# A change to a kernel

A Trainium2 kernel in raw Bass. Each change is traced through the code before it is run; then its result is given, and at the end why.

## The inputs

From the reference program:

~~~python
kernel_name = 'mk_decoder_postln_d2_seqx_r4_229e72'
~~~

The reference program's inputs, by name, type and shape:

~~~text
x: float32 [4, 512, 256]
ctx_1024: float32 [4, 1601, 256]
fside_1xSxS2_0: float32 [1, 512, 1601]
mask_BxS2_if1: int32 [4, 1601]
L0_attn_theta_K: float32 [256, 256]
L0_attn_theta_V: float32 [256, 256]
L0_attn_theta_Q: float32 [256, 256]
L0_attn_W0: float32 [256, 256]
L0_attn_b0: float32 [256]
L0_xattn_W1: float32 [256, 256]
L0_xattn_b1: float32 [256]
L0_xattn_W2: float32 [256, 256]
L0_xattn_b2: float32 [256]
L0_ffn_Wr: float32 [256, 8]
L0_ffn_br: float32 [8]
L0_ffn_Wi: float32 [8, 256, 1024]
L0_ffn_bi: float32 [8, 1024]
L0_ffn_Wg: float32 [8, 256, 1024]
L0_ffn_bg: float32 [8, 1024]
L0_ffn_Wo: float32 [8, 1024, 256]
L0_ffn_bo: float32 [8, 256]
L0_ffn_gamma: float32 [8, 256]
L0_ffn_beta: float32 [8, 256]
L1_attn_w_qkv: float32 [768, 256]
L1_attn_w_out: float32 [256, 256]
L1_xattn_Wq: float32 [256, 256]
L1_xattn_bq: float32 [256]
L1_xattn_Wk: float32 [256, 256]
L1_xattn_bk: float32 [256]
L1_xattn_Wv: float32 [256, 256]
L1_xattn_bv: float32 [256]
L1_xattn_Wo: float32 [256, 256]
L1_xattn_bo: float32 [256]
L1_ffn_ln_gamma: float32 [256]
L1_ffn_ln_beta: float32 [256]
L1_ffn_fc1_q: int32 [256, 1024]
L1_ffn_fc1_scales: float32 [2, 1024]
L1_ffn_fc1_bias: float32 [1024]
L1_ffn_fc2_q: int32 [1024, 256]
L1_ffn_fc2_scales: float32 [8, 256]
L1_ffn_fc2_bias: float32 [256]
~~~

## The kernel

This version passes the check below. Parts that the changes do not touch are left out, as marked.

~~~python
import math
from contextlib import ExitStack
import numpy as np
import concourse.bass as bass
from concourse import mybir
P = 128
B, S, D = 4, 512, 256
T = B * S
NT = T // P
KD = D // P
TPB = S // P
S2 = 1601
NK2 = (S2 + P - 1) // P
F = 1024
NF = F // P
E = 8
# ... lines 17 to 19 left out
F16 = mybir.dt.float16
# ... lines 21 to 26 left out
class Norm:
    def __init__(self, ctx, nc, name, X, eps, side=None):
        self.nc, self.X, self.eps = nc, X, eps
        sb = lambda n, s: ctx.enter_context(nc.sbuf_tensor(f"{name}_{n}", s, F32, side=side))
        sem = lambda n: ctx.enter_context(nc.semaphore(f"{name}_{n}"))
# ... lines 32 to 45 left out
    def statistics(self, dve, c, sum_ready, first=0, per=1):
        for t in range(c * TPB, (c + 1) * TPB):
            dve.wait_ge(sum_ready, first + t // per + 1)
# ... lines 49 to 57 left out
    def inverse_deviation(self, pool, c, tiles=None):
        first, end = tiles or (c * TPB, (c + 1) * TPB)
        g = slice(first, end)
        pool.wait_ge(self.mv_ready, end)
# ... lines 62 to 72 left out
    def normalize_of(self, dve, t):
        self.nc.vector.tensor_scalar(self.X[:, t, :], self.X[:, t, :], self.mv[:, t, 0:1], self.rstd[:, t:t + 1],
                                     ALU.subtract, ALU.mult).then_inc(self.normed, 1)
    def normalize(self, dve, c, out=None):
        out = self.X if out is None else out
        dve.wait_ge(self.rstd_ready, c + 1)
        for t in range(c * TPB, (c + 1) * TPB):
            self.nc.vector.tensor_scalar(out[:, t, :], self.X[:, t, :], self.mv[:, t, 0:1], self.rstd[:, t:t + 1],
                                         ALU.subtract, ALU.mult).then_inc(self.normed, 1)
    def finish(self, dve, sum_ready, first=0, out=None):
# ... lines 83 to 87 left out
def spin(nc, bank, ident, x, n):
    for _ in range(n):
        nc.tensor.matmul(bank, ident, x, start=True, stop=True)
# ... lines 91 to 98 left out
def copy_turned(nc, act, dst, banks, c, turned, copied):
    for h in range(KD):
        act.wait_ge(turned, KD * c + h + 1)
        nc.scalar.activation(dst[:, h, c * S:(c + 1) * S], banks[h][:], ACT.Copy).then_inc(copied, 1)
# ... lines 103 to 108 stand in the diff
    thKT, thQT, thVT = (sb(n, [P, KD, D]) for n in ("thKT", "thQT", "thVT"))
# ... lines 110 to 116 stand in the diff
    GQ = sb("GQ", [P, B * TPB * (TPB + 1) // 2 * P])
    YI = sb("YI", [P, B, S])
    XY = sb("XY", [P, B, 2, TPB * HB])
# ... lines 120 to 125 stand in the diff
    norm = Norm(ctx, nc, "A_norm", X, LN_EPS)
    loaded, small_loaded, x_loaded = sem("loaded"), sem("small_loaded"), sem("x_loaded")
# ... lines 128 to 133 stand in the diff
    acc_ready, rhs_ready, u_ready, u_copied = sem("acc_ready"), sem("rhs_ready"), sem("u_ready"), sem("u_copied")
    out_ready, sum_ready, xb_ready = sem("out_ready"), sem("sum_ready"), sem("xb_ready")
    turned, copied = sem("turned"), sem("copied")
# ... lines 137 to 143 stand in the diff
        order.append((mine, 1 + sum(1 for m, _ in order if m == mine)))
    def wait_copied(eng, n):
        mine, count = order[n]
        eng.wait_ge(act_copied if mine else dve_copied, count)
    last_proj = max(n for n, (k, _) in enumerate(plain) if k in ("KT", "QT"))
# ... lines 149 to 151 left out
    blocks = [(b, i) for i in range(TPB) for b in range(B)]
    def diagonal(b, rows, columns):
        v = GN[:, b * ROW:b * ROW + TPB * (S + P)].rearrange("p (j c) -> p j c", c=S + P)
        return v[halves[rows], :, halves[columns]]
# ... lines 156 to 161 left out
    def full(b, rows, columns):
        return YI[:, b, :].rearrange("p (j c) -> p j c", c=P)[halves[rows], :, halves[columns]]
    with nc.Block() as block:
        @block.sync
# ... lines 166 to 175 stand in the diff
                sp.dma_start(t[:], rows(n)).then_inc(start_loaded, 16)
            sp.dma_start(ident[:], dram["identity"]).then_inc(loaded, 16)
            sp.dma_start(b0[:], dram["L0_attn_b0"].partition_broadcast(P)).then_inc(small_loaded, 16)
            sp.dma_start(masks[:], dram["ttt_masks"]).then_inc(small_loaded, 16)
            sp.dma_start(X[:], dram["x"].rearrange("(t p) d -> p t d", p=P)).then_inc(x_loaded, 16)
            sp.wait_ge(product, last_proj + 1)
            early.sync(sp)
            sp.wait_ge(product, len(plain))
            early.sync_pieces(sp, xcx_ready, len(steps))
        @block.tensor
        def _(pe):
            mm = nc.tensor.matmul
            for n, (kind, w) in enumerate(plain):
# ... lines 189 to 216 stand in the diff
            def masked_product(n):
                m, b = steps[n]
                cx = view(banks[n % 2][:, 0:TPB * HB])
# ... lines 220 to 227 left out
                for j in range(TPB):
                    if n < small_steps:
                        for h, r in enumerate(halves):
# ... lines 231 to 236 left out
            def both_sides(n):
                m, b = steps[n]
                out = banks[2 + b][:].rearrange("p (i j c) -> p i j c", i=2, c=HB)
                product, transposed = view(P1[:, n % 4, :]), view(XY[:, b, 1, :])
# ... lines 241 to 251 left out
                if n in EARLY_AT:
                    early.tensor(pe, banks[6:8], EARLY_AT.index(n))
# ... lines 254 to 260 left out
            def places_of(n):
                b, i = blocks[n]
                return b, i, slice(b * S + i * P, b * S + (i + 1) * P)
            def known(n):
                b, i, tok = places_of(n)
# ... lines 266 to 273 stand in the diff
                    last = mm(acc[:, 0:D], GN[:, b * ROW + j * S + i * P:b * ROW + j * S + (i + 1) * P],
                              U[:, b * TPB + j, :], start=False, stop=(j == i - 1))
                last.then_inc(acc_ready, 1)
            def output(n):
                b, i, tok = places_of(n)
                if n < 2:
                    pe.wait_ge(inverse_ready, n + 3)
# ... lines 281 to 287 stand in the diff
            def solve(n):
                b, i, _ = places_of(n)
# ... lines 290 to 294 left out
                mm(banks[2 + n % 2][:, 0:D], YI[:, b, i * P:(i + 1) * P], R[:, n % 2, :], start=True, stop=True).then_inc(u_ready, 1)
            def output_own(n):
                b, i, _ = places_of(n)
                pe.wait_ge(u_copied, n + 1)
                mm(banks[4 + n % 2][:, 0:D], GQ[:, to_queries(b, i, i):to_queries(b, i, i) + P],
# ... lines 300 to 302 left out
            for n, (b, i) in enumerate(blocks):
# ... lines 304 to 312 left out
            for c in range(B - 2, B):
                turn_group(nc, pe, X, ident[:], banks[6:8], c, norm.normed, copied, turned)
# ... lines 315 to 335 stand in the diff
                act.wait_ge(cleared, 1)
                act.wait_ge(inv_ready, small_steps - B + b + 1)
                for h, r in enumerate(halves):
                    nc.scalar.activation(full(b, h, h), view(XY[:, b, 1, :])[r], ACT.Copy).then_inc(blocks_placed, 1)
            for n, (m, b) in enumerate(steps):
# ... lines 341 to 344 left out
                nc.scalar.activation(P1[r, n % 4, :], banks[n % 2][r, 0:TPB * HB], ACT.Copy).then_inc(cx_copied, 1)
                if n > small_steps:
                    place_blocks(b - 1)
                if n - 1 in EARLY_AT:
                    early.scalar(act, banks[6:8], EARLY_AT.index(n - 1))
            place_blocks(B - 1)
            for n, (b, i) in enumerate(blocks):
                act.wait_ge(u_ready, n + 1)
                nc.scalar.activation(U[:, b * TPB + i, :], banks[2 + n % 2][:, 0:D], ACT.Copy).then_inc(u_copied, 1)
# ... lines 354 to 356 left out
            for c in range(B - 2, B):
                copy_turned(nc, act, XT, banks[6:8], c, turned, copied)
# ... lines 359 to 366 stand in the diff
                for q, m in enumerate((LEVELS - 1, 0)):
                    x = view(XY[:, b, q, :])
                    tt(x, view(G64[:, b, :]), four(m), ALU.mult).then_inc(start_tmp, 1)
                    pool.wait_ge(start_tmp, 2 * b + q + 1)
                    tt(x, x, four(LEVELS), ALU.add).then_inc(start_ready, 1)
            for b in range(B - 1):
                start(b)
            for n in range(small_steps):
# ... lines 375 to 379 left out
                tt(view(CT[:, n % 4, :]), view(G64[:, b, :]), four(m), ALU.mult).then_inc(mask_ready, 1)
                if n in PIECES_AT:
                    early.piece(pool, *divmod(PIECES_AT.index(n), 3))
# ... lines 383 to 388 left out
                    early.scale_bias(pool)
            for c in range(2, B):
# ... lines 391 to 396 stand in the diff
                if (kind, w) == ("M1", 0):
                    dve.wait_ge(start_loaded, 64)
                    dve.wait_ge(small_loaded, 32)
                    dve.wait_ge(x_loaded, 16)
                dve.wait_ge(product, n + 1)
# ... lines 402 to 418 stand in the diff
                    nc.vector.tensor_tensor(X[:, t, :], X[:, t, :], b0[:], ALU.add).then_inc(xb_ready, 1)
                    if ("GK", w) in CONTEXT_AT:
                        early.context_low(dve, CONTEXT_AT.index(("GK", w)))
                if kind == "GQ" and w[1] == TPB - 1:
                    b = w[0]
                    wait_copied(dve, n - 1)
                    for h, r in enumerate(halves):
                        nc.vector.tensor_copy(view(G64[:, b, :])[r], diagonal(b, h, h)).then_inc(packed, 1)
            for n, (m, b) in enumerate(steps):
                bank = banks[2 + b]
                if n < small_steps:
                    dve.wait_ge(xcx_ready, n + 1)
                    both = XY[:, b].rearrange("p i c -> p (i c)")
                    nc.vector.tensor_tensor(both, both, bank[:], ALU.add).then_inc(inv_ready, 1)
# ... lines 433 to 435 left out
                nc.vector.tensor_copy(full(b, 0, 1), view(bank[:, TPB * HB:])[halves[0]]).then_inc(inverse_ready, 1)
# ... lines 437 to 449 left out
            def right_side(n):
# ... lines 451 to 453 left out
                nc.vector.tensor_tensor(R[:, n % 2, :], banks[n % 2][:, 0:D], b0[:], ALU.add).then_inc(rhs_ready, 1)
# ... lines 455 to 480 left out
W_SCALE = 16.0
# ... lines 482 to 512 left out
    last = S2 // KEY_CHUNK - 1
    return c * KEY_CHUNK, S2 - last * KEY_CHUNK if c == last else KEY_CHUNK
class Early:
    def __init__(self, ctx, nc, dram):
        self.nc, self.dram = nc, dram
        sb = lambda n, s, dt=F32: ctx.enter_context(nc.sbuf_tensor(f"early_{n}", s, dt))
        sem = lambda n: ctx.enter_context(nc.semaphore(f"early_{n}"))
        self.G, self.g = sb("G", [P, KD, D]), sb("g", [P, KD])
        self.ctxT, self.bias, self.more = sb("ctxT", [P, 2, S2]), sb("bias", [P, S2]), sb("more", [P, 2, S2])
# ... lines 522 to 525 left out
        self.product, self.copied, self.bias_scaled = sem("product"), sem("copied"), sem("bias_scaled")
# ... lines 527 to 532 left out
    def sync(self, sp):
# ... lines 534 to 540 left out
        sp.dma_start(self.bias[:], dram["fside"][0:P]).then_inc(self.bias_loaded, 16)
# ... lines 542 to 561 left out
    def tensor(self, pe, banks, kind):
# ... lines 563 to 566 left out
        for h in range(2):
# ... lines 568 to 571 left out
            last.then_inc(self.product, 1)
    def scalar(self, act, banks, kind):
        a = self.nc.scalar.activation
        q = Q_SCALE * float(D) ** -0.5
        for h in range(2):
            act.wait_ge(self.product, 2 * kind + h + 1)
# ... lines 578 to 586 left out
    def context_high(self, act, k):
        act.wait_ge(self.ctx_loaded, 16 * KD)
        self.nc.scalar.activation(self.T_parts[:, 0, k, :], self.ctxT[:, k, :], ACT.Copy, scale=C_SCALE).then_inc(self.T_high, 1)
    def context_low(self, dve, k):
        dve.wait_ge(self.T_high, k + 1)
        self.nc.vector.scalar_tensor_tensor(self.T_parts[:, 1, k, :], self.ctxT[:, k, :], C_SCALE, self.T_parts[:, 0, k, :],
                                            ALU.mult, ALU.subtract).then_inc(self.T_low, 1)
# ... lines 594 to 599 left out
    def queries_high(self, act, banks):
        for m in range(KD):
            act.wait_ge(self.asked, m + 1)
            self.nc.scalar.activation(self.q_parts[:, 0, m, :], banks[m][:], ACT.Identity, bias=self.g[:, m:m + 1]).then_inc(self.q_high, 1)
    def queries_low(self, dve, banks):
        for m in range(KD):
            dve.wait_ge(self.q_high, m + 1)
            self.nc.vector.scalar_tensor_tensor(self.q_parts[:, 1, m, :], banks[m][:], self.g[:, m:m + 1], self.q_parts[:, 0, m, :],
                                                ALU.add, ALU.subtract).then_inc(self.q_low, 1)
    def scale_bias(self, pool):
        pool.wait_ge(self.bias_loaded, 16)
        self.nc.gpsimd.tensor_scalar(self.bias[:], self.bias[:], S_SCALE, 0.0, ALU.mult, ALU.add).then_inc(self.bias_scaled, 1)
    def piece(self, pool, n, step):
# ... lines 613 to 621 left out
        else:
            pool.wait_ge(self.high, n + 1)
            g.tensor_tensor(self.parts[:, 1, :], self.w, self.parts[:, 0, :], ALU.subtract).then_inc(self.low, 1)
class Route:
    def __init__(self, ctx, nc, dram, XT):
        self.nc, self.dram, self.XT = nc, dram, XT
        sb = lambda n, s, dt=F32: ctx.enter_context(nc.sbuf_tensor(f"route_{n}", s, dt, side="right"))
        sem = lambda n: ctx.enter_context(nc.semaphore(f"route_{n}"))
# ... lines 630 to 639 left out
    def tensor(self, pe, c, out, tiles=range(TPB)):
        if c == 0:
            pe.wait_ge(self.loaded, 48)
        for t in tiles:
            at = (c * TPB + t) * P
# ... lines 645 to 647 left out
    def vector(self, dve, c, out, nth=None, first=0, end=TPB):
        v, u, nth, tiles = self.nc.vector, c % 2, c if nth is None else nth, range(first, end)
        dve.wait_ge(self.routed, nth + 1)
        v.tensor_tensor(self.logits[:, u, first:end], out[:, first * E:end * E].rearrange("p (t e) -> p t e", e=E),
                        self.br[:].rearrange("p (a e) -> p a e", a=1).broadcast_to([P, end - first, E]), ALU.add).then_inc(self.logits_ready, 1)
# ... lines 653 to 665 left out
        self.first = len(self.jobs)
# ... lines 667 to 679 left out
        self.index = {job: j for j, job in enumerate(self.jobs)}
# ... lines 681 to 687 left out
def phase_cross0(nc, ctx, dram, X, XT, ident, early, route):
    sb = lambda n, s, dt=F32: ctx.enter_context(nc.sbuf_tensor(f"B_{n}", s, dt))
    sem = lambda n: ctx.enter_context(nc.semaphore(f"B_{n}"))
# ... lines 691 to 693 left out
    bias = sb("bias", [P, TPB - 1, S2])
# ... lines 695 to 701 left out
    ring = [ctx.enter_context(nc.psum_tensor(f"B_ring{i}", [P, S], F32)) for i in range(3)]
# ... lines 703 to 729 left out
        return sum(kind in "qp" for kind, _, _ in uses[:r])
    def highs(r):
        return sum(kind in "qpx" for kind, _, _ in uses[:r])
# ... lines 733 to 749 left out
        _, b, i = job
# ... lines 751 to 757 left out
    with nc.Block() as block:
# ... lines 759 to 806 left out
        def _(pe):
            mm = nc.tensor.matmul
# ... lines 809 to 838 left out
            def turn_probs(n, g):
                r = use[("p", n, g)]
                ring_free(r)
                for q, kt in enumerate(groups[g]):
                    rows = key_rows(kt)
# ... lines 844 to 853 left out
            def attend(n):
# ... lines 855 to 862 left out
                for kt in range(NK2):
                    rows = key_rows(kt)
# ... lines 865 to 909 left out
        def prob_group(n, g, a):
            k0, k1 = groups[g][0], groups[g][-1] + 1
            r = key_rows(k1 - 1) if k1 - k0 == 1 else P
            bank = ring[use[("p", n, g)] % 3]
# ... lines 914 to 1101 left out
class Carried:
    def __init__(self, ctx, nc, dram):
        self.dram = dram
        self.y_rows = nc.dram_tensor("y_rows", (PAIRS * P + COLS * P, D), F32, kind="Internal").ap()
# ... lines 1106 to 1108 left out
        sb = lambda n, s, dt=F32: ctx.enter_context(nc.sbuf_tensor(f"carried_{n}", s, dt, side="right"))
# ... lines 1110 to 1118 left out
def phase_moe(nc, ctx, held, dram, X, XT, ident, gathered, carried, route):
    sb = lambda n, s, dt=F32: ctx.enter_context(nc.sbuf_tensor(f"C_{n}", s, dt))
    ps = lambda n, s: ctx.enter_context(nc.psum_tensor(f"C_{n}", s, F32))
    sem = lambda n: held.enter_context(nc.semaphore(f"C_{n}"))
# ... lines 1123 to 1129 left out
    bias = sb("bias", [P, E, 2 * NF])
# ... lines 1131 to 1133 left out
    upto, before = sb("upto", [P, E * NT]), sb("before", [P, E * NT])
# ... lines 1135 to 1138 left out
    at, at_k = sb("at", [P, E, NT]), sb("at_k", [P, 2, E, NT])
# ... lines 1140 to 1154 left out
    R = sb("R", [P, 2, 2, D])
# ... lines 1156 to 1161 left out
    xT_ps = ps("xT", [P, KD, SLOTS])
# ... lines 1163 to 1181 left out
    with nc.Block(no_gpsimd_drain=True) as block:
# ... lines 1183 to 1202 left out
        def _(pe):
            mm = nc.tensor.matmul
# ... lines 1205 to 1227 left out
            def first(s, j):
# ... lines 1229 to 1255 left out
            for s in range(TILES + 1):
                at = round_x_after(s)
# ... lines 1258 to 1272 left out
        def _(act):
# ... lines 1274 to 1283 left out
            def gates(s, j):
# ... lines 1285 to 1291 left out
                nc.scalar.activation(gelu[:, pair % 2, i, 0:w], y_ps[n % Y_BANKS][:, 0, 0:w], ACT.Gelu, bias=b_cols[:, u, j:j + 1],
                                     scale=1.0 / W_SCALE).then_inc(gelu_ready, 1)
                nc.scalar.activation(gate[:, pair % 2, i, 0:w], y_ps[n % Y_BANKS][:, 1, 0:w], ACT.Tanh, bias=b_cols[:, u, NF + j:NF + j + 1],
                                     scale=0.5 / W_SCALE).then_inc(gate_ready, 1)
# ... lines 1296 to 1366 left out
        def _(dve):
# ... lines 1368 to 1502 left out
            def scale(s, q):
# ... lines 1504 to 1538 left out
STACK = 3 * DH
# ... lines 1540 to 1546 left out
HALF = P // 2
GROUPS = UNITS // STRIPS
SPLIT_SLOTS = 4
class HeadPlaces:
# ... lines 1551 to 1554 left out
        self.R = STACK + extra
        sb = lambda n, s, dt=F32: ctx.enter_context(nc.sbuf_tensor(f"{name}_{n}", s, dt))
# ... lines 1557 to 1565 left out
    def load_consts(self, sp):
        k_const, q_const = self.consts
        for a in range(2):
            at = a * HALF + STACK + (0 if self.causal else 1)
# ... lines 1570 to 1573 left out
        for sem, count in self.stored:
# ... lines 1575 to 1583 left out
class Heads:
    def __init__(self, ctx, nc, name, n_keys, places, V, ATT, idents, tri, ahead, behind, order, start=None):
        self.nc, self.n_keys, self.causal, self.start = nc, n_keys, places.causal, start
        self.places, self.KS, self.QS, self.slots, self.R = places, places.KS, places.QS, places.slots, places.R
# ... lines 1588 to 1603 left out
        sb = lambda n, s, dt=F32: ctx.enter_context(nc.sbuf_tensor(f"{name}_{n}", s, dt))
        ps = lambda n, s, dt=F32: ctx.enter_context(nc.psum_tensor(f"{name}_{n}", s, dt))
        sem = lambda n: ctx.enter_context(nc.semaphore(f"{name}_{n}"))
# ... lines 1607 to 1628 left out
        s, m, v, rows, token = 0, self.n_max + self.ahead, -self.behind, 1, 0
# ... lines 1630 to 1681 left out
        last = max(k for k in range(self.n_scores) if k % self.ring == i)
# ... lines 1683 to 1688 left out
    def load_rows(self, sp, g):
# ... lines 1690 to 1692 left out
        for a in range(2):
            at = a * HALF + self.R
# ... lines 1695 to 1702 left out
    def maxima_of(self, pe, n, m):
# ... lines 1704 to 1709 left out
        bank, k0 = self.max_ps[n % 2], c * (self.cw - 1)
# ... lines 1711 to 1735 left out
    def scores_of(self, pe, s):
        g, first, w = self.op_parts(s)
# ... lines 1738 to 1742 left out
        for i in range(first, first + w):
            (kt, r), u = self.tiles[i // STRIPS], i % STRIPS
            p, a = divmod(u, 2)
            rows = slice(a * HALF, a * HALF + self.R + 2)
# ... lines 1747 to 1750 left out
    def bias_scores(self, pe, s):
        g, first, w = self.op_parts(s)
# ... lines 1753 to 1774 left out
        for kind, k in self.walk():
# ... lines 1776 to 1805 left out
        before = self.tiles_before(g, i + w - 1)
# ... lines 1807 to 1811 left out
        self.nc.scalar.activation(dst, src, ACT.Exp, scale=1.0 / SCORE).then_inc(self.exp_done, 1)
    def scalar(self, act):
        for kind, k in self.walk():
# ... lines 1815 to 1853 left out
        for kind, k in self.walk():
# ... lines 1855 to 1864 left out
    def __init__(self, ctx, nc, name, X, XT, ATT, ident, WoT, bias, side=None):
        self.nc, self.X, self.XT, self.ATT, self.ident, self.WoT, self.bias, self.name = nc, X, XT, ATT, ident, WoT, bias, name
        sem = lambda n: ctx.enter_context(nc.semaphore(f"{name}_{n}"))
        sb = lambda n, shape: ctx.enter_context(nc.sbuf_tensor(f"{name}_{n}", shape, F32, side=side))
# ... lines 1869 to 1962 left out
        sem = lambda n: ctx.enter_context(nc.semaphore(f"W_{n}"))
# ... lines 1964 to 2003 left out
        sb = lambda n, s, dt=F32: ctx.enter_context(nc.sbuf_tensor(f"F_{n}", s, dt, side="right"))
        sem = lambda n: ctx.enter_context(nc.semaphore(f"F_{n}"))
        self.nc, self.dram, self.X, self.XT, self.ATT, self.ident, self.weights = nc, dram, X, XT, ATT, ident, weights
        self.after = OutProjection(ctx, nc, "Eo", X, XT, ATT, ident, dram["cross_WoT"], (dram["bo"], dram["bv"]), "right")
# ... lines 2008 to 2013 left out
        self.after.turn_ps = [banks[0][:, h, :] for h in range(KD)]
        self.after.out_ps = [banks[1][:, i, :].rearrange("p (q d) -> p q d", d=D) for i in range(2)]
# ... lines 2016 to 2056 left out
        v, after = self.nc.vector, self.after
# ... lines 2058 to 2092 left out
        after, norm_in = self.after, self.norm_in
# ... lines 2094 to 2134 left out
def phase_self(nc, ctx, dram, X, XT, ident, ATT, carried, loaded):
    qd, kd = (nc.dram_tensor(f"D_{n}", (3, UNITS, DH, S), F16, kind="Internal").ap() for n in ("qd", "kd"))
# ... lines 2137 to 2142 left out
    with ExitStack() as own:
        sb = lambda n, s, dt=F32: own.enter_context(nc.sbuf_tensor(f"D_{n}", s, dt))
        sem = lambda n: own.enter_context(nc.semaphore(f"D_{n}"))
# ... lines 2146 to 2150 left out
        banks = [own.enter_context(nc.psum_tensor(f"D_bank{i}", [P, S], F32)) for i in range(SPLIT_SLOTS)]
# ... lines 2152 to 2157 left out
        product, high_ready, low_ready = (sems(n, SPLIT_SLOTS) for n in ("product", "high_ready", "low_ready"))
# ... lines 2159 to 2163 left out
        with nc.Block(no_gpsimd_drain=True) as block:
            @block.sync
            def _(sp):
# ... lines 2167 to 2170 left out
                for b in range(1, B):
                    for k in range(2):
                        rows = carried.y_rows[(k * NT + b * TPB) * P:(k * NT + (b + 1) * TPB) * P]
# ... lines 2174 to 2183 left out
            def _(pe):
                mm = nc.tensor.matmul
# ... lines 2186 to 2215 left out
            def _(act):
# ... lines 2217 to 2221 left out
                def copy_value(b, n):
                    t = b * TPB + n
                    act.wait_ge(v_product, t + 1)
                    nc.scalar.activation(V[:, n, b * H * VW:(b + 1) * H * VW].rearrange("p (h v) -> p h v", v=VW)[:, :, 0:DH],
                                         v_ps[t % 2][:].rearrange("p (h d) -> p h d", d=DH), ACT.Copy,
                                         scale=1.0 / W_SCALE).then_inc(v_copied, 1)
# ... lines 2228 to 2251 left out
            def _(dve):
# ... lines 2253 to 2267 left out
                def rest_x(b):
                    for h in range(KD):
                        at = slice(b * S, (b + 1) * S)
# ... lines 2271 to 2303 left out
def phase_cross1(nc, ctx, last, dram, X, XT, ident, ATT, weight_parts, loaded, weights_moved):
    qd = nc.dram_tensor("E_qd", (2 * 3, UNITS, DH // 2, S), F16, kind="Internal").ap()
    kd = nc.dram_tensor("E_kd", (2 * 3, UNITS, DH // 2, S2), F16, kind="Internal").ap()
# ... lines 2307 to 2327 left out
    with ExitStack() as own:
        sb = lambda n, s, dt=F32: own.enter_context(nc.sbuf_tensor(f"E_{n}", s, dt))
        sem = lambda n: own.enter_context(nc.semaphore(f"E_{n}"))
# ... lines 2331 to 2342 left out
        after = OutProjection(own, nc, "Do", X, XT, ATT, ident, dram["self_WoT"], None)
# ... lines 2344 to 2349 left out
        product, rotated, summed, kept, high_ready, low_ready = (sem(n) for n in ("product", "rotated", "summed", "kept", "high_ready", "low_ready"))
# ... lines 2351 to 2361 left out
        def first_sync(sp):
            def load_context(n):
# ... lines 2364 to 2366 left out
                at = slice(2 * KD * c0, 2 * KD * (c0 + w))
# ... lines 2368 to 2387 left out
            def store(p):
# ... lines 2389 to 2393 left out
                dst, first, last = (qd, slice(2, 6), slice(0, 2)) if n is None else (kd, slice(0, 4), slice(4, 6))
# ... lines 2395 to 2406 left out
        def first_tensor(pe):
            mm = nc.tensor.matmul
# ... lines 2409 to 2421 left out
            def key(n):
                pe.wait_ge(ctx_loaded[n % RING], 16 * (n // RING + 1))
                project(key_at[n])
                for i in ops_of[n]:
# ... lines 2426 to 2430 left out
                    for q, kt in enumerate(kts):
                        r, at = key_rows(kt), kt * P
# ... lines 2433 to 2495 left out
        def first_gpsimd(pool):
            tt = nc.gpsimd.tensor_tensor
# ... lines 2498 to 2524 left out
        def first_vector(dve):
# ... lines 2526 to 2535 left out
            for n in range(ITEMS):
                b, kn, c0, w = part_of(n)
                bias = bq if kn is None else bk
# ... lines 2539 to 2612 left out
def phase_last(nc, ctx, dram, X, XT, ident, ATT, weight_parts, out, start):
    sb = lambda n, s, dt=F32: ctx.enter_context(nc.sbuf_tensor(f"F_{n}", s, dt))
    ps = lambda n, s: ctx.enter_context(nc.psum_tensor(f"F_{n}", s, F32))
    sem = lambda n: ctx.enter_context(nc.semaphore(f"F_{n}"))
# ... lines 2617 to 2620 left out
    after, norm_in, gamma, beta, HT, HT_parts = start.after, start.norm_in, start.gamma, start.beta, start.HT, start.HT_parts
# ... lines 2622 to 2631 left out
    with nc.Block() as block:
# ... lines 2633 to 2643 left out
        def _(pe):
            mm = nc.tensor.matmul
# ... lines 2646 to 2693 left out
        def _(act):
            def turn(c):
                for h in range(KD):
# ... lines 2697 to 2699 left out
                    nc.scalar.activation(HT[:, c % 2, h, :], turn_ps[h][:], ACT.Identity,
                                         bias=beta[:, h:h + 1], scale=gamma[:, h:h + 1]).then_inc(copied, 1)
                act.wait_ge(copied, KD * (c + 1))
                nc.scalar.copy(HT_parts[:, c, 0], HT[:, c % 2]).then_inc(ht_high, 1)
            def sigmoid(n):
# ... lines 2705 to 2707 left out
                nc.scalar.activation(sig[:, n % 2, :], y1_ps[n % 2][:], ACT.Sigmoid, bias=b1[:, n % NF:n % NF + 1]).then_inc(sig_ready, 1)
# ... lines 2709 to 2730 left out
        def _(pool):
            tt = nc.gpsimd.tensor_tensor
            def low(n):
                c, j = divmod(n, NF)
                pool.wait_ge(hidden_high, n + 1)
                tt(hidden_parts[:, c % 2, 1, j, :], hidden[:, n % 4, :], hidden_parts[:, c % 2, 0, j, :], ALU.subtract).then_inc(hidden_low, 1)
# ... lines 2737 to 2810 left out
            norm_out.normalize(dve, B - 1)
def lay_out(a, columns):
    x = a["x"].reshape(T, D)
# ... lines 2814 to 2820 stand in the diff
    self_q_rows = stacks([(block == t) * SCORE for t in range(CAUSAL)], S, 4)
    self_k_rows = stacks([(block > t) * -10000.0 for t in range(CAUSAL)] + [np.full(S, SCORE)] * 2, S, 4)
    cross_q_rows, cross_k_rows = stacks([np.full(S, MASK)], S, 3), stacks([np.full(S2, SCORE)] * 2, S2, 3)
    pairs = np.concatenate([np.arange(0, D, 2), np.arange(1, D, 2)])
    inv_freq = (1.0 / 10000.0 ** (np.arange(0, DH, 2, dtype=np.float32) / np.float32(DH))).astype(np.float32)
    angle = (np.arange(S2, dtype=np.float32)[None, :] * np.concatenate([inv_freq, inv_freq])[:, None]).astype(np.float64)
    even, odd = np.tile(angle[0::2], (H, 1)), np.tile(angle[1::2], (H, 1))
    rotary = (np.stack([np.cos(even), -np.sin(even), np.cos(odd), np.sin(odd)], axis=1) / E_SCALE).astype(np.float32)
    slots = np.arange(COLS)[None, :] * P + np.arange(P)[:, None]
    parts = {"steps": np.concatenate([np.arange(STEPS) * SLOTS, np.arange(STEPS) * SLOTS + P]),
             "tiles": np.concatenate([np.arange(WIDE), np.arange(NARROW)]),
             "part": np.arange(P)[:, None], "spare": PAIRS * P + slots}
    moe_table = np.concatenate([np.broadcast_to(parts[n], (P, w.stop - w.start)) for n, w in TABLE.items()], axis=1).astype(np.float32)
    moe_lists = np.tile(np.concatenate([np.repeat(np.arange(P), GROUP), np.repeat(np.arange(COLS), GROUP), np.arange(PAIRS) + 1]), (P, 1)).astype(np.float16)
    moe_prefix = np.stack([i < j, np.ones((P, P), bool)], axis=1).astype(np.float16)
    laid = {
# ... lines 2837 to 2841 left out
        "moe_lanes": np.tile(np.arange(E), (P, 1)).astype(np.float32), "moe_table": moe_table, "moe_lists": moe_lists, "moe_prefix": moe_prefix,
# ... lines 2843 to 2845 left out
        "expert_tail": np.tile(np.stack([a["L0_ffn_bo"], a["L0_ffn_gamma"], a["L0_ffn_beta"]], axis=1), (P, 1, 1, 1)),
# ... lines 2847 to 2875 left out
        XT = ctx.enter_context(nc.sbuf_tensor("XT", [P, KD, T], F32))
# ... lines 2877 to 2927 left out
~~~

## The check

Each version is built for the chip and then run in the instruction-level simulator with its race detector on. The run must end, and the outputs must be finite and agree with the reference within bounds. A version can fail by a data race, a semaphore race, a deadlock, NaN or inf, wrong values, a read of memory that it has not written, or a refusal by the build. The simulator fills memory that was never written with NaN and refuses most reads of bytes that still belong to an earlier tile.

## Change 1, to the kernel above

~~~diff
--- before.py
+++ after.py
@@ -103,6 +103,8 @@
 LEVELS = 7
 HB = P // 2
 ETA = 0.01 * 2.0 / D
+T_SCALE = 16.0
+G_SCALE = T_SCALE * T_SCALE
 def phase_ttt(nc, ctx, dram, X, XT, ident, early):
     sb = lambda n, s, dt=F32: ctx.enter_context(nc.sbuf_tensor(f"A_{n}", s, dt))
     sem = lambda n: ctx.enter_context(nc.semaphore(f"A_{n}"))
@@ -110,7 +112,7 @@
     thK, thQ, W0T = (sb(n, [P, KD, D]) for n in ("thK", "thQ", "W0T"))
     b0 = sb("b0", [P, D])
     masks = sb("masks", [P, (LEVELS + 1) * HB + P])
-    M1, M2 = sb("M1", [P, KD, D]), sb("M2", [P, KD, D])
+    M_parts = sb("M_parts", [P, 2, 2, KD, D], F16)
     KT, QT = sb("KT", [P, KD, T]), sb("QT", [P, KD, T])
     ROW = TPB * S
     GN = sb("GN", [P, B * ROW + S])
@@ -120,6 +122,13 @@
     early_flat = early.more[:].rearrange("p s w -> p (s w)")
     G64, CT, P1 = (early_flat[:, i * 4 * TPB * HB:(i + 1) * 4 * TPB * HB].rearrange("p (b c) -> p b c", b=4) for i in range(3))
     R = sb("R", [P, 2, D])
+    M1 = R
+    tokens = GN[:, 0:KD * T].rearrange("p (k t) -> p k t", k=KD)
+    thetas = [GN[:, KD * T + i * KD * D:KD * T + (i + 1) * KD * D] for i in range(2)]
+    def token_half(a, k, b, first=0, end=S):
+        return XT[:, k, b * S:(b + 1) * S].bitcast(F16)[:, a * S + first:a * S + end]
+    def theta_half(i, a):
+        return (thKT, thQT)[i][:].rearrange("p k d -> p (k d)").bitcast(F16)[:, a * KD * D:(a + 1) * KD * D]
     U = KT[:, :, :].rearrange("p k t -> p (k t)").rearrange("p (n d) -> p n d", d=D)
     banks = [ctx.enter_context(nc.psum_tensor(f"A_bank{i}", [P, S], F32)) for i in range(8)]
     early.places(thKT[:], thQT[:], sb("small", [P, 3 * KD])[:], thK[:], QT[:])
@@ -128,6 +137,8 @@
     proj_loaded, start_loaded, xT_loaded = [sem(f"proj_loaded{i}") for i in range(2)], sem("start_loaded"), [sem(f"xT_loaded{b}") for b in range(B)]
     product, act_copied, dve_copied = sem("product"), sem("act_copied"), sem("dve_copied")
     packed, cleared = sem("packed"), sem("cleared")
+    token_high, token_low, theta_high, theta_low = sem("token_high"), sem("token_low"), sem("theta_high"), sem("theta_low")
+    first_low, both_high, m2_high, m1_high, m1_low = sem("first_low"), sem("both_high"), sem("m2_high"), sem("m1_high"), sem("m1_low")
     mask_ready, start_tmp, start_ready = sem("mask_ready"), sem("start_tmp"), sem("start_ready")
     cx_ready, cx_copied = sem("cx_ready"), sem("cx_copied")
     xcx_ready, inv_ready, inverse_ready, blocks_placed = sem("xcx_ready"), sem("inv_ready"), sem("inverse_ready"), sem("blocks_placed")
@@ -137,7 +148,12 @@
     plain = [(w, (h, b)) for b in range(B) for w in ("KT", "QT") for h in range(KD)]
     plain += [("M2", h) for h in range(KD)] + [("M1", h) for h in range(KD)]
     plain += [(w, (b, j)) for b in range(B) for j in range(TPB) for w in ("GK", "GQ")]
-    by_act = {"M2", "KT", "GK"}
+    by_act = {"GK"}
+    PRODUCTS = ((0, 0), (0, 1), (1, 0))
+    projected = [n for n, (k, _) in enumerate(plain) if k in ("KT", "QT")]
+    parts_of = {"KT": KT, "QT": QT}
+    def half_of(kind, k, a, first, end):
+        return parts_of[kind][:, k, :].bitcast(F16)[:, a * T + first:a * T + end]
     order = []
     for kind, _ in plain:
         mine = kind in by_act
@@ -166,10 +182,10 @@
         def _(sp):
             rows = lambda n: dram[n].rearrange("(k p) d -> p k d", p=P)
             def load_tokens(b):
-                sp.dma_start(XT[:, :, b * S:(b + 1) * S], rows("xT")[:, :, b * S:(b + 1) * S]).then_inc(xT_loaded[b], 16)
-            sp.dma_start(thKT[:], rows("thKT")).then_inc(proj_loaded[0], 16)
+                sp.dma_start(tokens[:, :, b * S:(b + 1) * S], rows("xT")[:, :, b * S:(b + 1) * S]).then_inc(xT_loaded[b], 16)
+            sp.dma_start(thetas[0].rearrange("p (k d) -> p k d", d=D), rows("thKT")).then_inc(proj_loaded[0], 16)
             load_tokens(0)
-            sp.dma_start(thQT[:], rows("thQT")).then_inc(proj_loaded[1], 16)
+            sp.dma_start(thetas[1].rearrange("p (k d) -> p k d", d=D), rows("thQT")).then_inc(proj_loaded[1], 16)
             for b in range(1, B):
                 load_tokens(b)
             for t, n in ((thQ, "L0_attn_theta_Q"), (thK, "L0_attn_theta_K"), (W0T, "W0T"), (thVT, "thVT")):
@@ -189,28 +205,30 @@
                 bank = banks[n % 8]
                 if n >= 8:
                     wait_copied(pe, n - 8)
-                if kind in ("KT", "QT") and w[0] == 0:
-                    if w[1] == 0:
-                        pe.wait_ge(proj_loaded[0 if kind == "KT" else 1], 16)
-                    pe.wait_ge(xT_loaded[w[1]], 16)
+                if kind in ("KT", "QT") and w[0] == 0 and w[1] == 0:
+                    pe.wait_ge(theta_low, 1 if kind == "KT" else 2)
                 if (kind, w) == ("M2", 0):
                     pe.wait_ge(start_loaded, 64)
                 if kind in ("GK", "GQ") and w == (0, 0) and kind == "GK":
                     wait_copied(pe, last_proj)
-                    wait_copied(pe, last_proj - 1)
                 for k in range(KD):
                     if kind in ("M1", "M2"):
-                        lhsT, rhs, o = (thK if kind == "M1" else thQ)[:, k, w * P:(w + 1) * P], W0T[:, k, :], bank[:, 0:D]
-                    elif kind in ("KT", "QT"):
-                        h, b = w
-                        lhsT, rhs, o = (thKT if kind == "KT" else thQT)[:, k, h * P:(h + 1) * P], XT[:, k, b * S:(b + 1) * S], bank[:]
-                    else:
-                        b, j = w
-                        at = b * S + j * P
-                        lhsT = KT[:, k, at:at + P]
-                        rhs = (KT if kind == "GK" else QT)[:, k, at:(b + 1) * S]
-                        o = bank[:, j * P:S]
-                    last = mm(o, lhsT, rhs, start=(k == 0), stop=(k == KD - 1))
+                        last = mm(bank[:, 0:D], (thK if kind == "M1" else thQ)[:, k, w * P:(w + 1) * P], W0T[:, k, :],
+                                  start=(k == 0), stop=(k == KD - 1))
+                        continue
+                    if kind == "KT" and w[0] == 0:
+                        pe.wait_ge(token_low if w[1] else first_low, KD * max(w[1] - 1, 0) + k + 1)
+                    for i, (x, y) in enumerate(PRODUCTS):
+                        if kind in ("KT", "QT"):
+                            h, b = w
+                            lhsT = theta_half(0 if kind == "KT" else 1, x)[:, k * D + h * P:k * D + (h + 1) * P]
+                            rhs, o = token_half(y, k, b), bank[:]
+                        else:
+                            b, j = w
+                            at = b * S + j * P
+                            lhsT = half_of("KT", k, x, at, at + P)
+                            rhs, o = half_of("KT" if kind == "GK" else "QT", k, y, at, (b + 1) * S), bank[:, j * P:S]
+                        last = mm(o, lhsT, rhs, start=(k == 0 and i == 0), stop=(k == KD - 1 and i == 2))
                 last.then_inc(product, 1)
             for n in range(len(plain) - 8, len(plain)):
                 wait_copied(pe, n)
@@ -266,8 +284,12 @@
                 acc = banks[n % 2]
                 if n >= 2:
                     pe.wait_ge(rhs_ready, n - 1)
+                if n == 0:
+                    pe.wait_ge(m1_low, KD)
                 for k in range(KD):
-                    last = mm(acc[:, 0:D], XT[:, k, tok], M1[:, k, :], start=(k == 0), stop=(i == 0 and k == KD - 1))
+                    for q, (x, y) in enumerate(PRODUCTS):
+                        last = mm(acc[:, 0:D], token_half(x, k, b, i * P, (i + 1) * P), M_parts[:, 0, y, k, :], start=(k == 0 and q == 0),
+                                  stop=(i == 0 and k == KD - 1 and q == 2))
                 if i > 0:
                     pe.wait_ge(u_copied, (i - 1) * B + b + 1)
                 for j in range(i):
@@ -281,7 +303,8 @@
                 else:
                     pe.wait_ge(sum_ready, n - 1)
                 for k in range(KD):
-                    mm(banks[4 + n % 2][:, 0:D], XT[:, k, tok], M2[:, k, :], start=(k == 0), stop=False)
+                    for q, (x, y) in enumerate(PRODUCTS):
+                        mm(banks[4 + n % 2][:, 0:D], token_half(x, k, b, i * P, (i + 1) * P), M_parts[:, 1, y, k, :], start=(k == 0 and q == 0), stop=False)
                 for j in range(i):
                     mm(banks[4 + n % 2][:, 0:D], GQ[:, to_queries(b, j, i):to_queries(b, j, i) + P],
                        U[:, b * TPB + j, :], start=False, stop=False)
@@ -315,21 +338,41 @@
             spin(nc, banks[2][:], ident[:], XT[:, 0, 0:S], 1)
         @block.scalar
         def _(act):
+            def tokens_high(b):
+                act.wait_ge(xT_loaded[b], 16)
+                for k in range(KD):
+                    nc.scalar.activation(token_half(0, k, b), tokens[:, k, b * S:(b + 1) * S], ACT.Copy).then_inc(token_high, 1)
+            def thetas_high(i):
+                act.wait_ge(proj_loaded[i], 16)
+                nc.scalar.activation(theta_half(i, 0), thetas[i], ACT.Copy,
+                                     scale=T_SCALE).then_inc(theta_high, 1)
+            thetas_high(0)
+            tokens_high(0)
+            thetas_high(1)
+            tokens_high(1)
             for n, (kind, w) in enumerate(plain):
+                bank = banks[n % 8]
+                if kind in ("KT", "QT"):
+                    h, b = w
+                    act.wait_ge(product, n + 1)
+                    nc.scalar.activation(half_of(kind, h, 0, b * S, (b + 1) * S), bank[:], ACT.Copy).then_inc(both_high, 1)
+                    if (kind, h) == ("KT", 0) and 1 <= b < B - 1:
+                        tokens_high(b + 1)
+                    continue
+                if kind == "M2":
+                    act.wait_ge(product, n + 1)
+                    nc.scalar.activation(M_parts[:, 1, 0, w, :], bank[:, 0:D], ACT.Copy).then_inc(m2_high, 1)
+                    continue
+                if kind == "M1":
+                    wait_copied(act, n)
+                    nc.scalar.activation(M_parts[:, 0, 0, w, :], M1[:, w, :], ACT.Copy).then_inc(m1_high, 1)
+                    continue
                 if kind not in by_act:
                     continue
                 act.wait_ge(product, n + 1)
-                bank = banks[n % 8]
-                if kind == "M2":
-                    o = nc.scalar.activation(M2[:, w, :], bank[:, 0:D], ACT.Copy)
-                elif kind == "KT":
-                    h, b = w
-                    o = nc.scalar.activation(KT[:, h, b * S:(b + 1) * S], bank[:], ACT.Copy)
-                else:
-                    b, j = w
-                    o = nc.scalar.activation(GN[:, b * ROW + j * (S + P):b * ROW + (j + 1) * S], bank[:, j * P:S],
-                                             ACT.Copy, bias=-ETA, scale=-ETA)
-                o.then_inc(act_copied, 1)
+                b, j = w
+                nc.scalar.activation(GN[:, b * ROW + j * (S + P):b * ROW + (j + 1) * S], bank[:, j * P:S],
+                                     ACT.Copy, bias=-ETA, scale=-ETA / G_SCALE).then_inc(act_copied, 1)
                 if (kind, w) in CONTEXT_AT:
                     early.context_high(act, CONTEXT_AT.index((kind, w)))
             def place_blocks(b):
@@ -359,8 +402,15 @@
         @block.gpsimd
         def _(pool):
             norm.setup(pool)
+            tt = nc.gpsimd.tensor_tensor
+            for b in range(1, B):
+                for k in range(KD):
+                    pool.wait_ge(token_high, KD * b + k + 1)
+                    tt(token_half(1, k, b), tokens[:, k, b * S:(b + 1) * S], token_half(0, k, b), ALU.subtract).then_inc(token_low, 1)
+            for h in range(KD):
+                pool.wait_ge(m1_high, h + 1)
+                tt(M_parts[:, 0, 1, h, :], M1[:, h, :], M_parts[:, 0, 0, h, :], ALU.subtract).then_inc(m1_low, 1)
             pool.wait_ge(small_loaded, 32)
-            tt = nc.gpsimd.tensor_tensor
             nc.gpsimd.memset(YI[:].rearrange("p b s -> p (b s)"), 0.0).then_inc(cleared, 1)
             def start(b):
                 pool.wait_ge(packed, 2 * (b + 1))
@@ -391,6 +441,14 @@
                 norm.inverse_deviation(pool, c)
         @block.vector
         def _(dve):
+            def thetas_low(i):
+                dve.wait_ge(theta_high, i + 1)
+                nc.vector.scalar_tensor_tensor(theta_half(i, 1), thetas[i], T_SCALE, theta_half(i, 0), ALU.mult, ALU.subtract).then_inc(theta_low, 1)
+            thetas_low(0)
+            for k in range(KD):
+                dve.wait_ge(token_high, k + 1)
+                nc.vector.tensor_tensor(token_half(1, k, 0), tokens[:, k, 0:S], token_half(0, k, 0), ALU.subtract).then_inc(first_low, 1)
+            thetas_low(1)
             for n, (kind, w) in enumerate(plain):
                 if kind in by_act:
                     continue
@@ -402,17 +460,22 @@
                 bank = banks[n % 8]
                 if kind == "M1":
                     o = nc.vector.tensor_tensor(M1[:, w, :], bank[:, 0:D], thVT[:, w, :], ALU.subtract)
-                elif kind == "QT":
+                elif kind == "M2":
+                    dve.wait_ge(m2_high, w + 1)
+                    o = nc.vector.tensor_tensor(M_parts[:, 1, 1, w, :], bank[:, 0:D], M_parts[:, 1, 0, w, :], ALU.subtract)
+                elif kind in ("KT", "QT"):
                     h, b = w
-                    o = nc.vector.tensor_copy(QT[:, h, b * S:(b + 1) * S], bank[:])
+                    at = (b * S, (b + 1) * S)
+                    dve.wait_ge(both_high, projected.index(n) + 1)
+                    o = nc.vector.tensor_tensor(half_of(kind, h, 1, *at), bank[:], half_of(kind, h, 0, *at), ALU.subtract)
                 else:
                     b, j = w
                     at = to_queries(b, j, j)
-                    o = nc.vector.scalar_tensor_tensor(GQ[:, at:at + P], bank[:, j * P:(j + 1) * P], 1.0,
+                    o = nc.vector.scalar_tensor_tensor(GQ[:, at:at + P], bank[:, j * P:(j + 1) * P], G_SCALE,
                                                        masks[:, (LEVELS + 1) * HB:], ALU.add, ALU.mult)
                     if j < TPB - 1:
                         o = nc.vector.tensor_scalar(GQ[:, at + P:at + S - j * P], bank[:, (j + 1) * P:S],
-                                                    1.0, -ETA, ALU.add, ALU.mult)
+                                                    G_SCALE, -ETA / G_SCALE, ALU.add, ALU.mult)
                 o.then_inc(dve_copied, 1)
                 if kind == "GQ":
                     t = w[0] * TPB + w[1]
@@ -2814,7 +2877,7 @@
     i, j = np.meshgrid(np.arange(P), np.arange(P))
     quadrant = [((i >> m + 1) == (j >> m + 1)) & ((i >> m) % 2 == 1) & ((j >> m) % 2 == 0) for m in range(LEVELS - 1)]
     blocks = [np.tile(x[0:HB, 0:HB], (2, 1)) for x in quadrant + [quadrant[0].T, i == j]]
-    ttt_masks = np.concatenate([q.astype(np.float32) for q in blocks] + [np.where(j <= i, -ETA, 0.0).astype(np.float32)], axis=1)
+    ttt_masks = np.concatenate([q.astype(np.float32) for q in blocks] + [np.where(j <= i, -ETA / G_SCALE, 0.0).astype(np.float32)], axis=1)
     causal_tri = np.where(np.stack([i > j, j > i], axis=1), -10000.0, 0.0).astype(np.float16)
     block = np.arange(S) // P
     stacks = lambda rows, n, slots: np.repeat(np.array(rows, np.float16).reshape(-1, 1, n), 2 * slots, axis=1)
~~~

### Trace

1. Hunks in order.
 - Constants `T_SCALE = 16.0`, `G_SCALE = 256`.
 - `M1, M2` (2 x 2 x 256 x 4 = 4096 bytes) are replaced by `M_parts` F16 (2·2·2·256·2 = 4096 bytes).
 - `M1 = R`. `tokens` and `thetas` are views of GN. `token_half` views XT, `theta_half` views thKT/thQT, `half_of` views KT/QT.
 - Nine new semaphores. `by_act = {"GK"}`.
 - SP loads xT and the thetas into GN.
 - PE runs three F16 products per k and has new waits. `known` and `output` read `token_half` and `M_parts`.
 - ACT makes high halves. Pool makes low halves of tokens 1..3 and of M1. DVE makes the other low halves and uses the G_SCALE arithmetic.
 - The causal mask becomes `-ETA / G_SCALE`.

2. Bounds. GN has 4·2048 + 512 = 8704 columns. `tokens` takes 0..4095 and `thetas` takes 4096..4607 and 4608..5119, so all fit. `token_half` bitcasts 512 fp32 columns to 1024 F16, high 0..511 and low 512..1023, within batch b's own bytes of XT. `half_of` bitcasts 2048 fp32 to 4096 F16, low at 2048..4095. `theta_half` covers 1024 F16 as 0..511 and 512..1023. `R` is [P, 2, 256], which matches `M1[:, w, :]` for w = 0, 1. SBUF growth is zero.

3. Start of the run. ACT: `proj_loaded[0]`, theta_high 1; `xT_loaded[0]`, token_high 1, 2; theta_high 2; token_high 3, 4. DVE: theta_high ≥ 1 gives theta_low 1; token_high ≥ 1, 2 gives first_low 1, 2; theta_high ≥ 2 gives theta_low 2. PE for KT (0,0) waits theta_low ≥ 1, then `first_low` ≥ 1 and ≥ 2. Each low write follows a wait on its high write, so both halves are written and ordered before PE reads. The DMA bytes reach DVE through ACT's completed instruction, which itself waited on the DMA's full 16.

4. Can the batch order deadlock? Pool for b = 1 waits token_high ≥ 3, 4; b = 2 waits 5, 6; b = 3 waits 7, 8. ACT issues `tokens_high(b + 1)` after KT h = 0 of b = 1 and b = 2. That needs product of KT (0,1), which needs token_low 1, 2, already supplied from `tokens_high(1)`. KT (0,2) needs token_low 3, 4; KT (0,3) needs 5, 6. Every edge points backward; no cycle.

5. Copy counts. `plain` has 16 KT/QT, M2 at 16 and 17, M1 at 18 and 19, then GK/GQ. With `by_act` reduced, n = 0..19 all count in dve_copied as 1..20, and DVE gives one increment to each. ACT uses both_high 1..16 in plain order; DVE waits `projected.index(n) + 1`. At n = 8 PE waits dve_copied ≥ 1: DVE has finished bank 0 and it had waited for ACT's read. ACT and DVE therefore never read one bank together, and PE does not write under either. For M2, `m2_high` ≥ w + 1 does the same. For M1 only DVE reads the bank; ACT reads SBUF after dve_copied ≥ 19 or 20.

6. The removed `wait_copied(pe, last_proj - 1)`: n = 14 and n = 15 are both QT, which DVE copied before the change too. Now last_proj = 15 gives dve_copied ≥ 16, covering all lows, and each low waited on its high. The earlier wait is contained in it.

7. GN reuse. ACT's GK (0,0) writes columns 0..511, which are tokens. Are Pool and DVE finished reading? PE waited token_low ≥ 6, first_low ≥ 2 and theta_low ≥ 2 before KT/QT ended; ACT waits `product` of GK. All reads, the thetas under batch 2's GN region included, are ordered before these writes. ACT's own token reads complete before the token_high increments that the low halves wait for.

8. R reuse. `right_side(n)` writes R. Its waiting lines are left out, but it reads acc from `known(n)`. PE in `known(0)` waits `m1_low` ≥ 2, so Pool's reads of M1 and, through m1_high, ACT's reads are complete before the first acc is produced. The same wait covers both M1 halves of `M_parts`. The M2 halves are covered by the end-of-plain waits, whose dve_copied counts exceed 18.

9. Pool's moved prologue: it waits m1_high, which needs ACT after dve_copied 19, which needs DVE's M1 after start_loaded, small_loaded and x_loaded. None needs `cleared`, which `place_blocks` waits for later on ACT. No cycle. The moved `tt` is defined before its uses.

10. thKT, thQT and QT are given to `early`. SP waits product ≥ 16 before `early.sync`, and PE's theta reads are all in n ≤ 15. QT is read until the last GQ, and `early.sync_pieces` waits `len(plain)`. Those bodies are mostly unprinted, yet the last reader of each region stays at the same product as before.

11. XT reuse. `copy_turned` writes fp32 over batch c after `turned`, which needs that batch normalised and so its `known` and `output` matmuls complete. The final `spin` reads `XT[:, 0, 0:S]` as fp32. Would F16 pairs make NaN there? A fp32 exponent of all ones requires an upper F16 exponent of all ones, which finite F16 values never have.

12. Legality. PE operands are F16 on both sides, output fp32 in PSUM. The mixed subtraction on Pool has the form of `piece`: fp32 minus F16 into `parts`. The DVE form matches `context_low`. DVE reads at most one PSUM tensor per instruction. The accumulation group starts at k = 0, q = 0 only; later fp32 matmuls use start=False in the same bank, whose bits remain set on those columns.

13. Values. K and Q each carry 16, so banks carry 256·KK for GK and 256·KQ for GQ. GK: -ETA·bank/256 - ETA = -ETA(1 + KK). GQ off-diagonal: (bank + 256)(-ETA/256) = -ETA(1 + KQ). Diagonal: the mask holds -ETA/256 with (bank + 256), equal. `known` and `output` use unscaled tokens and unscaled M halves, as before. Dropping low·low costs about 2^-22 relative. F16 range is ample if K is of order one, since 16·K stays far below 65504; the drawn magnitudes are not printed.

14. Weighing. No ordering or value fault was found. The riskiest new access is the overwrite of GN tokens and thetas by GK results; PE's `token_low`, `first_low` and `theta_low` waits ahead of `product` close it. The remaining risk is precision ahead of expert routing and the omitted `early` lines. Forecast: the version passes.

Verdict before the run: it passes the check (chance of passing: 84 in 100).

### Result

The version passed the check. It also gave the right result on a Trainium2 chip.

## Why change 1 passed

A near version failed with a semaphore race:

~~~text
SemaphoreRace: Pool (I-1752) increments semaphore 165:A_token_low from 2 to 3 and is not ordered after PE (I-108)'s wait for it >= 1, which can be met by DVE (I-1911) (incremented it to 1) and also by this update: on hardware the wait may pass after either.
~~~

From that version to this one:

~~~diff
--- before.py
+++ after.py
@@ -139,5 +139,5 @@
     packed, cleared = sem("packed"), sem("cleared")
     token_high, token_low, theta_high, theta_low = sem("token_high"), sem("token_low"), sem("theta_high"), sem("theta_low")
-    both_high, m2_high, m1_high, m1_low = sem("both_high"), sem("m2_high"), sem("m1_high"), sem("m1_low")
+    first_low, both_high, m2_high, m1_high, m1_low = sem("first_low"), sem("both_high"), sem("m2_high"), sem("m1_high"), sem("m1_low")
     mask_ready, start_tmp, start_ready = sem("mask_ready"), sem("start_tmp"), sem("start_ready")
     cx_ready, cx_copied = sem("cx_ready"), sem("cx_copied")
@@ -218,5 +218,5 @@
                         continue
                     if kind == "KT" and w[0] == 0:
-                        pe.wait_ge(token_low, KD * w[1] + k + 1)
+                        pe.wait_ge(token_low if w[1] else first_low, KD * max(w[1] - 1, 0) + k + 1)
                     for i, (x, y) in enumerate(PRODUCTS):
                         if kind in ("KT", "QT"):
@@ -448,5 +448,5 @@
             for k in range(KD):
                 dve.wait_ge(token_high, k + 1)
-                nc.vector.tensor_tensor(token_half(1, k, 0), tokens[:, k, 0:S], token_half(0, k, 0), ALU.subtract).then_inc(token_low, 1)
+                nc.vector.tensor_tensor(token_half(1, k, 0), tokens[:, k, 0:S], token_half(0, k, 0), ALU.subtract).then_inc(first_low, 1)
             thetas_low(1)
             for n, (kind, w) in enumerate(plain):
~~~

The fragile place is the pair of low-half producers. DVE subtracts batch 0 and Pool subtracts batches 1 to 3. Pool's first subtraction waits only `pool.wait_ge(token_high, KD * b + k + 1)`, that is ≥ 3. ACT supplies this through `tokens_high(1)` without needing any PE product.

In the near version both engines incremented `token_low`, and PE's first wait was ≥ 1. The message names that wait, DVE's increment to 1 and Pool's increment from 2 to 3. Nothing held Pool back until the wait had passed, or until DVE had made the increment that the wait counts. If Pool had come first, PE could have read `token_half(1, 0, 0)` before DVE wrote it; that order was not run.

Here DVE increments `first_low` and Pool alone increments `token_low`. PE selects with `pe.wait_ge(token_low if w[1] else first_low, KD * max(w[1] - 1, 0) + k + 1)`: `first_low` ≥ 1, 2 for batch 0, then `token_low` ≥ 1, 2, then 3, 4, then 5, 6. Each count now has one producer, which increments in its own program order, so a value identifies the subtraction that finished.

The deciding rule, that a wait must not be satisfiable by an unordered increment from another engine in place of an increment that it counts, comes from the message. The code shows the missing order.

The trace in hindsight. Step 3 decided it in part: it traced batch 0 through `first_low` ≥ 1 and ≥ 2, and step 4 traced Pool's counts up to 6. Neither step asked whether two engines could meet one wait, which is the fault of the near version; step 14 named the GN overwrite as the riskiest access instead. Step 10 rested on left-out `early` bodies, step 8 on the left-out waits of `right_side`, step 11 on left-out lines before the turns, and step 13 on unprinted input magnitudes. The simulator pass settles the doubts about precision and the `early` lines for the check; the chip run gave the right result too.

To carry over. When work that feeds one counted wait is split between two engines, check for every threshold whether the other engine's increment could arrive first. If the wait does not count that increment too, and nothing orders it after the wait or after the increments that the wait counts, add such an order or give each producer its own semaphore and count.
